# A change to a kernel

A Trainium2 kernel in raw Bass. Each change is traced through the code before it is run; then its result is given, and at the end why.

## The kernel

This version passes the check below. Parts that the changes do not touch are left out, as marked.

~~~python
import math
from contextlib import ExitStack
import numpy as np
import concourse.bass as bass
from concourse import mybir
P = 128
F = 96
# ... lines 8 to 13 stand in the diff
MSG_EPS = 1e-7
EPS = 1e-5
BIG = 1e38
HC = 8
PARTS = 3
AK = PARTS * PARTS * EDGE_DIM
SLOTS = 4
PACK = 4
REPEAT = 1024
NOW = 2
BATCH = 8
MATRICES = ["W0", "W_node", "W_src", "W_dst", "W_ef"]
BIAS = {"W0": 0}
CONVS = 4
COLUMNS = ["b_node", "g_node", "beta_node", "b_edge", "g_edge", "beta_edge", "b_msg", "g_msg", "beta_msg"]
SOFT, MESSAGE = range(2)
PASSES = [SOFT, MESSAGE]
def joints(n_edges):
    return math.ceil(edge_tiles(n_edges) / P)
def edge_tiles(n_edges):
    return RING * math.ceil(n_edges / (TE * RING))
def node_tiles(n_nodes):
    return GT * math.ceil(n_nodes / (P * GT))
def wait(eng, semaphore, value):
    if not (isinstance(value, int) and value <= 0):
        eng.wait_ge(semaphore, value)
class Chain:
    def __init__(self, eng, semaphore):
        self.eng, self.semaphore, self.base, self.n = eng, semaphore, 0, 0
# ... lines 43 to 46 left out
def build(nc, n_edges, x_in, chunk_last_in, node_rows_in, dst_cols_in, dst_before_in, dst_seq_in, src_cols_in, node_cols_in, next_row_in,
# ... lines 48 to 54 left out
    ET = edge_tiles(n_edges)
    EI = ET // RING
    EP = ET * TE
    NT = node_tiles(n_nodes)
    NG = NT // GT
# ... lines 60 to 64 left out
    CB = math.ceil(CN / P)
    assert CN <= P * HC
    EXT = joints(n_edges)
    KB = NT + EXT
    JOBS = EXT + NT
    assert n_nodes < NP and EXT == 2 and TE <= 2048 and JOBS == 51 and SLOTS == 4
    PARTS_F = PARTS * F
    PACKS = math.ceil(NT / PACK)
    SCATTERS = math.ceil(n_edges / P)
    EARLY = ET * NOW
    LATE = CN - EARLY
    BATCHES = math.ceil((SCATTERS - EARLY) / BATCH)
    assert LATE > 0 and SCATTERS > EARLY
    FIRST_ROUNDS = 7
    ROWS_DONE = [1 + math.ceil((min((i + 1) * P * CH, SCATTERS) - EARLY) / BATCH) for i in range(EXT)]
    assert ROWS_DONE[-1] == BATCHES + 1
    ctx = ExitStack()
    with ctx:
        def sb(name, shape, t=f32):
            return ctx.enter_context(nc.sbuf_tensor(name, shape, t))
        def dram(name, shape, t=f32):
            return nc.dram_tensor(name, shape, t, kind="Internal").ap()
        def sem(name):
            return ctx.enter_context(nc.semaphore(name))
        def ring_sems(name):
            return [sem(f"{name}{s}") for s in range(RING)]
        def sems(suffix, names):
            return {n: sem(f"{n}_{suffix}") for n in names.split()}
# ... lines 93 to 98 left out
        CELLS = JOBS * P * KB * P
        adj_all = dram("adj", [CELLS + (RING * NOW + LATE) * P, 1], f16)
        adj = adj_all[0:CELLS, :].rearrange("(t p c) a -> t p (c a)", p=P, c=KB * P)
# ... lines 102 to 106 left out
        soft_sums_t = soft_sums.rearrange("(t p c) f -> t p (c f)", p=P, c=CH)
        sums_t = sums.rearrange("(t p c) f -> t p (c f)", p=P, c=CH)
        flag_t = flag_dram.rearrange("(t e) -> t e", e=2 * TE)
        caps_t = caps_dram[1:EP + 1].rearrange("(t e) -> t e", e=2 * TE)
        def node_rows(table, g):
            return table.rearrange("(k p) f -> p k f", p=P)[:, bass.ds(g * GT, GT), :]
        gather_table = [relu_table, src_table]
        ident = sb("ident", [P, P])
        ones = sb("ones", [P, P])
        W = {n: sb(f"m_{n}", [F, F]) for n in MATRICES if n not in BIAS}
        W.update({n: sb(f"m_{n}", [F + 1, F]) for n in BIAS})
        col = {n: sb(f"c_{n}", [F, 1]) for n in COLUMNS}
        w_edge = sb("w_edge", [AK, F])
        w_edge_parts = sb("w_edge_parts", [AK, F], bf16)
        w_ef_scaled = sb("w_ef_scaled", [F, F])
        x_sb = sb("x_sb", [P, NT, F])
        hidden = sb("hidden", [P, NP])
        h_sb = hidden[:, 0:NT * F].rearrange("p (k f) -> p k f", f=F)
        node_feat = hidden[0:F, :]
        z_sb = hidden[:, 0:NT * F].rearrange("p (k f) -> p k f", f=F)
        end_row = sb("end_row", [P, NT], i32)
        dst_row = sb("dst_row", [P, NT], i32)
        first_rank = sb("first_rank", [1, CN], i32)
# ... lines 130 to 136 stand in the diff
            used = [0]
            def part(parts, width):
                used[0] += width
                assert used[0] <= tensor.shape[1], (used[0], tensor.shape)
                return tensor[0:parts, used[0] - width:used[0]]
            return part
        HALF_GROUPS = NG // 2
        ring = parts_of(area)
        src_rows = ring(P, RING * CH * F).rearrange("p (s c f) -> p s c f", s=RING, c=CH)
# ... lines 146 to 151 stand in the diff
        attr = sb("attr", [AK, RING, TE], bf16)
        dump = sb("dump", [F, GC])
        relu_dump = sb("relu_dump", [F, TE])
        second = sb("second", [P, 7680])
        early = sb("early", [P, KB * PARTS_F // 2])
        parts_of_y = [t[:, 0:KB * PARTS_F // 2].bitcast(bf16).rearrange("p (b c f) -> p b c f", c=PARTS, f=F)
                      for t in (early, second)]
        soft = parts_of(second)
        last_max = soft(F, 1 + RING * TE)
        caps = soft(F, RING * TE // 2).bitcast(bf16).rearrange("p (s e) -> p s e", s=RING)
        weight = soft(F, 2 * TE).rearrange("p (b e) -> p b e", b=2)
        weighted = soft(F, 2 * TE).rearrange("p (b e) -> p b e", b=2)
        message = parts_of(second)
        h_ring = message(F, 2 * TE).rearrange("p (b e) -> p b e", b=2)
        rank_hot = message(P, 2 * TE).rearrange("p (b e) -> p b e", b=2)
        keys = message(P, RING * TE).rearrange("p (b e) -> p b e", b=RING)
        same = message(P, CH * TE // 2).bitcast(bf16).rearrange("p (c e) -> p c e", c=CH)
        nodes = parts_of(second)
        grp, xg, res, sq, ng, dg = [nodes(P, GT * F).rearrange("p (k f) -> p k f", f=F) for _ in range(6)]
        fa, fx = nodes(F + 1, GC), nodes(F, GC)
        first = parts_of(area)
        seq_now, seq_before, seq_int = [first(P, SEQ).bitcast(i32) for _ in range(3)]
# ... lines 174 to 180 left out
        shared = KB * PARTS_F // 2 - CN
        src_cols = early[:, shared:].bitcast(i32)
        setup = parts_of(early[:, 0:shared])
        zeros = setup(P, KB * P // 4).bitcast(f16)
# ... lines 185 to 188 left out
        is_in = setup(P, GT * P).rearrange("p (k e) -> p k e", e=P)
        search_rows = [t.bitcast(i32).rearrange("p (k e) -> p k e", e=P) for t in (
            out_ring.rearrange("p s c f -> p (s c f)")[:, 0:HALF_GROUPS * GC],
            area[:, NT * 2 * F:NT * 2 * F + (NG - HALF_GROUPS) * GC])]
# ... lines 193 to 198 left out
        cells(P, KB * P // 4)
# ... lines 200 to 202 left out
        next_row, next_cols = sb("next_row", [P, ET], i32), sb("next_cols", [P, EXT], i32)
        joint_row, joint_block = sb("joint_row", [P, ET]), sb("joint_block", [P, EXT])
        joint_low, joint_tile = sb("joint_low", [P, EXT], i32), sb("joint_tile", [P, EXT], i32)
        joint_at, joint_cell = sb("joint_at", [P, EXT]), sb("joint_cell", [P, EXT], i32)
        tail = parts_of(area)
# ... lines 208 to 217 left out
        links = area[:, 2 * KB * P // 2:2 * KB * P // 2 + NT * EXT * P // 2].bitcast(f16)\
# ... lines 219 to 222 left out
        weigh = sb("weigh", [P, TE + (CH - 1) * P], bf16)
        early_cols = slice(0, (CH - 1) * P)
        own_cols = slice((CH - 1) * P, CH * P)
# ... lines 226 to 234 left out
        ef_sum, ef_sq = sb("ef_sum", [F, ET]), sb("ef_sq", [F, ET])
        mg_sum, mg_sq = sb("mg_sum", [F, ET]), sb("mg_sq", [F, ET])
        nd_sum, nd_sq = sb("nd_sum", [F, NG]), sb("nd_sq", [F, NG])
# ... lines 238 to 245 left out
        mean, rstd = sb("mean", [P, GT]), sb("rstd", [P, GT])
# ... lines 247 to 258 left out
        ps = ctx.enter_context(nc.psum_tensor("ps", [P, 8, 512], f32))
        def bank(b, parts=P, width=512):
            return ps[0:parts, b, 0:width]
        def projected_pack(b):
            return ps[:, 4 + 2 * b:6 + 2 * b, :].rearrange("p b (k n) -> p (b k) n", n=2 * P)
        DECAY_BANK = 4
        ROW_NUMBERS, WEIGHTS_BANK = 4, 5
        weigh_words = bank(WEIGHTS_BANK, P, (TE + (CH - 1) * P) // 2)
        weigh_ps = weigh_words.bitcast(bf16)
        def node_major(b):
            return ps[:, b:b + 2, :].rearrange("p b (k n) -> p (b k) n", n=P)
        def feature_major(b):
            return ps[0:F, b:b + 2, :].rearrange("p b n -> p (b n)")[:, 0:GC]
        weights_landed, x_landed = sem("weights_landed"), sem("x_landed")
        cols_landed, seq_landed = sem("cols_landed"), sem("seq_landed")
        pool_step, consts_made = sem("pool_step"), sem("consts_made")
        dve_step = sem("dve_step")
        flag_made = sem("flag_made")
        attr_in_landed, w_split = sem("attr_in_landed"), sem("w_split")
        attr_cast, attr_left = sem("attr_cast"), sem("attr_left")
        soft_stored, later_stored = sem("soft_stored"), sem("later_stored")
        WEIGHTS = len(MATRICES) + len(BIAS) + CONVS + len(COLUMNS)
        SOFT_STORES, LATER_STORES = 3 + 2 * PARTS, 2 + CB
        ranks_summed, ranks_made = sem("ranks_summed"), sem("ranks_made")
        starts_made = sem("starts_made")
# ... lines 284 to 290 stand in the diff
        coefs_made, ef_bias_summed = sem("coefs_made"), sem("ef_bias_summed")
        diags_made, rows_spread = sem("diags_made"), sem("rows_spread")
        idx_landed = sem("idx_landed")
# ... lines 294 to 300 stand in the diff
        ends_ready = sem("ends_ready")
        var_summed, rooted = sem("var_summed"), sem("rooted")
        coef_var_made, coef_rooted = sem("coef_var_made"), sem("coef_rooted")
        EDGE = "turned summed back copied"
        edge = [sems(f"e{p}", EDGE + {SOFT: " hid hrelu squared maxed scored parted expd weighed wrapped",
                                      MESSAGE: " hid hrelu squared relued placed counted"}[kind])
                for p, kind in enumerate(PASSES)]
        node = [sems(f"n{p}", "copied mixed normed kept taken"
                     + {SOFT: " prepared turned turned2 copied2 src_made src_kept dst_made dst_kept dst_stored stored nh_made"
                              " nh_kept nh_squared"}.get(kind, ""))
                for p, kind in enumerate(PASSES)]
        cells_in_landed, cells_made, joint_cells_made = sem("cells_in_landed"), sem("cells_made"), sem("joint_cells_made")
        keys_turned, keys_kept, keys_stored = sem("keys_turned"), sem("keys_kept"), sem("keys_stored")
        keys_landed = [sem(f"keys_landed{h}") for h in range(RING // 2)]
        zeros_made, adj_cleared, marked, redirected, joint_ones_made = (
            sem("zeros_made"), sem("adj_cleared"), sem("marked"), sem("redirected"), sem("joint_ones_made"))
        adj_made = [sem(f"adj_made{s}") for s in range(RING)]
        constants_kept = sem("constants_kept")
        late_redirected = sem("late_redirected")
        late_made, adj_ready = [sem(f"late_made{b}") for b in range(2)], sem("adj_ready")
        joint_landed, links_landed, linked = sem("joint_landed"), sem("links_landed"), sem("linked")
        held = sem("held")
        elsewhere_made = sem("elsewhere_made")
        slot_landed = [sem(f"slot_landed{s}") for s in range(SLOTS)]
        out_landed = [sem(f"out_landed{b}") for b in range(2)]
        conv = sems("conv", "summed_up reduced extended posted turned evicted projected zkept split kept centred rooted"
# ... lines 327 to 335 left out
        def over_tiles(eng, lead, lag=None):
            lead(0, 0)
            for u in range(EI):
                for s in range(RING):
                    if u * RING + s + 1 < ET:
# ... lines 341 to 353 left out
        def over_groups(eng, lead, lag, last=None, chain=None, steps=0, late=False):
# ... lines 355 to 359 left out
            with eng.Fori(1, NG - 1) as g:
# ... lines 361 to 369 left out
            if chain:
                chain.base, chain.n = start + steps * (NG - 1), 0
            lag(NG - 1)
            last(NG - 2)
            last(NG - 1)
# ... lines 375 to 377 left out
        def over_jobs(step, eng, chain=None, steps=0, jobs=JOBS, head=EXT + 1 + SLOTS):
            tail = jobs - SLOTS
            for j in range(head):
                step(j, j % SLOTS, j // SLOTS)
            start = chain.base + chain.n if chain else 0
            rounds = (tail - head) // SLOTS
            assert head + rounds * SLOTS == tail
            with eng.Fori(0, rounds) as u:
                if chain:
                    chain.base, chain.n = u * (SLOTS * steps) + start, 0
                for i in range(SLOTS):
                    step(u * SLOTS + (head + i), (head + i) % SLOTS, u + (head + i) // SLOTS)
                assert not chain or chain.n == SLOTS * steps, chain.n
            if chain:
                chain.base, chain.n = start + rounds * SLOTS * steps, 0
            for j in range(tail, jobs):
                step(j, j % SLOTS, j // SLOTS)
        def over_first_jobs(step, eng, between):
            head, tail = SLOTS + 1, NT - SLOTS
            for j in range(head):
                step(j, j % SLOTS, j // SLOTS)
            middle = head + FIRST_ROUNDS * SLOTS
            for at, rounds in ((head, FIRST_ROUNDS), (middle, (tail - middle) // SLOTS)):
                with eng.Fori(0, rounds) as u:
                    for i in range(at, at + SLOTS):
                        step(u * SLOTS + i, i % SLOTS, u + i // SLOTS)
                if at == head:
                    between()
            assert (tail - middle) % SLOTS == 0
            for j in range(tail, NT):
                step(j, j % SLOTS, j // SLOTS)
        def jobs_in_front(q):
            return NT + JOBS * (q - 1)
        def uses_of_slot(lane, q):
            return len(range(lane, NT, SLOTS)) + len(range(lane, JOBS, SLOTS)) * (q - 1) if q else 0
        def wait_for_tables(eng, p):
            if PASSES[p] == MESSAGE:
                eng.wait_ge(node[p - 1]["stored"], 16 * NG)
                eng.wait_ge(node[p - 1]["dst_stored"], 16 * NT)
        def norms_before(p):
            return NG * p
# ... lines 419 to 422 left out
        def _(sp):
# ... lines 424 to 462 left out
            for p, kind in enumerate(PASSES):
# ... lines 464 to 466 left out
                def load(u, h):
                    s = 2 * h
                    use, t, pair = p * EI + u, u * RING + s, u * (RING // 2) + h
                    one = bass.ds(pair, 1)
                    if kind == MESSAGE:
                        _, firsts = nc.values_load_multi_w_load_instructions(
                            first_rank[0:1, bass.ds(t * CH, 2 * CH)], engines=[mybir.EngineType.SP], min_val=0, max_val=NP,
                            skip_runtime_bounds_check_because="a count of runs, of which there are NP at most")
# ... lines 475 to 487 left out
                    else:
# ... lines 489 to 491 left out
                        wait(sp, e["turned"], t + 2 - RING)
                        sp.dma_start(ranks[:, s:s + 2, :].rearrange("p s e -> p (s e)"),
                                     ranks_t[one, :].to_broadcast([P, 2 * TE])).then_inc(ranks_landed[h], 16)
                        for c in range(2 * CH):
                            sp.dma_start(dst_rows[:, s + c // CH, c % CH, :], dst_table[bass.ds(firsts[c], P), :])\
                              .then_inc(window_landed[s + c // CH], 16)
# ... lines 498 to 501 left out
                if kind == SOFT:
                    for tile in range(EI, JOBS):
# ... lines 504 to 508 left out
                for u in range(1, EI):
# ... lines 510 to 522 left out
            sp.wait_ge(node[-1]["kept"], NG)
            def fill_first(j, lane, nth):
                if not (isinstance(j, int) and j < SLOTS):
                    sp.wait_ge(conv["summed_up"], j - (SLOTS - 1))
# ... lines 527 to 539 left out
            sp.dma_start(links, adj[0:NT, :, NT * P:KB * P].rearrange("t p (e n) -> p t e n", e=EXT)).then_inc(links_landed, 16)
            for q in range(1, CONVS):
                def fill(j, lane, nth):
                    if isinstance(j, int) and j < SLOTS:
                        if q > 1:
                            sp.wait_ge(conv["summed_up"], jobs_in_front(q) - (JOBS - 1 - lane) % SLOTS)
                        elif lane < EXT:
                            sp.wait_ge(conv["summed_up"], NT - (NT - 1 - lane) % SLOTS)
                        else:
                            sp.wait_ge(linked, EXT + NT)
                    else:
                        sp.wait_ge(conv["summed_up"], j + (jobs_in_front(q) - SLOTS + 1))
                    joint = isinstance(j, int) and j < EXT
                    at = NT + j if joint else j - EXT
                    width = NT if joint else KB
                    tile = adj[at, :, 0:width * P] if isinstance(at, int) else \
                        adj[bass.ds(at, 1), :, :].rearrange("a p c -> (a p) c")
# ... lines 557 to 561 left out
        def _(pool):
# ... lines 563 to 574 left out
            nc.gpsimd.memset(ident[:, :], 0.0)
# ... lines 576 to 580 left out
            nc.gpsimd.affine_select(out=ident[:, :], in_=ident[:, :], compare_op=ALU.not_equal, fill=1.0, base=0,
                                    pattern=[[-1, P]], channel_multiplier=1)
            nc.gpsimd.affine_select(out=shift, in_=shift, compare_op=ALU.not_equal, fill=1.0, base=1,
                                    pattern=[[-1, P]], channel_multiplier=1)
            chain.do(nc.gpsimd.affine_select(out=tri_bf[:, :], in_=tri_bf[:, :], compare_op=ALU.is_ge, fill=0.0, base=0,
                                             pattern=[[1, P]], channel_multiplier=-1))
            nc.gpsimd.affine_select(out=shift, in_=shift, compare_op=ALU.not_equal, fill=1.0, base=1 - P,
                                    pattern=[[-1, P]], channel_multiplier=1)
            nc.gpsimd.memset(tri_bf[0:1, :], 0.0).then_inc(consts_made, 1)
            nc.gpsimd.memset(zeros, 0.0).then_inc(zeros_made, 1)
            nc.gpsimd.memset(one_h[:, :], 1.0)
            nc.gpsimd.memset(weigh[:, early_cols], float(REPEAT))
            chain.do(nc.gpsimd.memset(weigh[:, CH * P - P:], 1.0))
            nc.gpsimd.affine_select(out=weigh[:, own_cols], in_=weigh[:, own_cols], compare_op=ALU.is_ge, fill=float(REPEAT),
                                    base=0, pattern=[[1, P]], channel_multiplier=-1)
            iota(iota_p[:, :], [[0, 1]], 1)
            nc.gpsimd.iota(elsewhere[:, :, :], pattern=[[P * NOW, RING], [P, NOW]], base=CELLS, channel_multiplier=1)
            nc.gpsimd.iota(joint_row[:, :], pattern=[[1, ET]], base=NP, channel_multiplier=0,
                           allow_small_or_imprecise_dtypes=True)
            nc.gpsimd.iota(joint_block[:, :], pattern=[[1, EXT]], base=NT, channel_multiplier=0,
                           allow_small_or_imprecise_dtypes=True).then_inc(consts_made, 1)
            pool.wait_ge(chunk_found, 1)
            for k in range(NT):
                g = k // GT
# ... lines 605 to 623 stand in the diff
                    for c in range(NOW):
                        pool.indirect_dma_start(
                            out=adj_all, out_offset=bass.IndirectOffsetOnAxis(ap=cell_ring[:, s, c:c + 1], axis=0),
                            in_=copies_ring[:, s, c:c + 1], in_offset=None).then_inc(adj_made[s], 16)
                if kind == SOFT:
                    pool.wait_ge(idx_landed, 16)
                    for t in range(ET):
                        gather(t)
                else:
                    pool.wait_ge(adj_cleared, 16 * 2 * JOBS)
                    for t in range(ET + 2):
                        if t < ET:
                            gather(t)
                        if t >= 3:
                            scatter(t - 3)
                    scatter(ET - 1)
                    pool.wait_ge(joint_cells_made, 1)
                    for i in range(EXT):
                        pool.indirect_dma_start(
                            out=adj_all, out_offset=bass.IndirectOffsetOnAxis(ap=joint_cell[:, i:i + 1], axis=0),
                            in_=one_h[:, :], in_offset=None).then_inc(joint_ones_made, 16)
                def ends_of(g):
                    groups = p * len(range(g % 2, NG, 2)) + g // 2 + 1
                    pool.wait_ge(ends_landed[g % 2], 16 * GT * groups)
                    pool.sem_inc(ends_ready, 1)
                pool.wait_ge(index_made, 1)
                for s in range(RING):
                    pool.wait_ge(sums_stored[s], 16 * EI * (p + 1))
                for g in range(NG):
                    for k in range(g * GT, (g + 1) * GT):
                        wide = 2 * F if kind == SOFT else F
                        pool.indirect_dma_start(out=ends[:, k, 0:wide], out_offset=None,
# ... lines 656 to 660 left out
                ends_of(NG - 1)
                if kind == MESSAGE:
# ... lines 663 to 667 left out
                    for s in range(RING):
                        pool.wait_ge(adj_made[s], 16 * NOW * EI)
                    pool.wait_ge(joint_ones_made, 16 * EXT)
                    pool.sem_inc(adj_ready, 1)
                    for i in range(BATCHES):
                        for c in range(i * BATCH, min((i + 1) * BATCH, SCATTERS - EARLY)):
                            pool.indirect_dma_start(
                                out=adj_all, out_offset=bass.IndirectOffsetOnAxis(ap=cell_late[:, c:c + 1], axis=0),
# ... lines 676 to 679 left out
                if kind == SOFT:
# ... lines 681 to 683 left out
                    for g in range(NG):
                        pool.wait_ge(n["dst_kept"], g + 1)
                        for k in range(GT):
                            at = dst_row[:, g * GT + k:g * GT + k + 1]
                            pool.indirect_dma_start(out=dst_table, out_offset=bass.IndirectOffsetOnAxis(ap=at, axis=0),
                                                    in_=dg[:, k, :], in_offset=None).then_inc(n["dst_stored"], 16)
        @block.tensor
        def _(pe):
# ... lines 692 to 700 left out
            for b in range(CB):
                m = min(P, CN - b * P)
                nc.tensor.matmul(ps[0:m, 4 + b // 4, (b % 4) * P:(b % 4 + 1) * P], starts[:, b * P:b * P + m], tri_bf[:, :],
                                 start=True, stop=True)
            for h in range(2):
                last = nc.tensor.matmul(bank(2 + h, 1, CN // 2), ones_bf[:, :], starts[:, h * CN // 2:(h + 1) * CN // 2],
                                        start=True, stop=True)
            last.then_inc(ranks_summed, 1)
            pe.wait_ge(summed_up_to, 1)
            nc.tensor.matmul(bank(7, P, NT), shift, up_to, start=True, stop=True).then_inc(shifted, 1)
            pe.wait_ge(deg_made, 1)
            pe.wait_ge(ranks_made, 1)
            nc.tensor.matmul(bank(3, P, NT), tri[:, :], has[:, :], start=True, stop=True)
            nc.tensor.matmul(bank(4, P, NT), ones[:, :], has[:, :], start=True, stop=True).then_inc(prefix_summed, 1)
            pe.wait_ge(soft_stored, 16 * SOFT_STORES)
            pe.wait_ge(weights_landed, 16 * WEIGHTS)
            for p, kind in enumerate(PASSES):
                e, n = edge[p], node[p]
                def project(u, s):
                    t = u * RING + s
                    wait(pe, attr_landed[s // 2], (p * EI + u + 1) * 16)
                    wait(pe, e["hrelu"], t - 1)
                    nc.tensor.matmul(bank(6 + s % 2, F), w_edge_parts[:, :], attr[:, s, :], start=True, stop=True)\
# ... lines 724 to 733 stand in the diff
                    wait(pe, e["hrelu"], t + 1)
# ... lines 735 to 746 stand in the diff
                def turn_back(u, s):
                    t = u * RING + s
                    wait(pe, e["summed"], t + 1)
                    wait(pe, e["copied"], t if kind == SOFT else t - 1)
                    for r, b in ((sum_ring, 2), (num_ring, 3)) if kind == SOFT else ((sum_ring, 2 + s % 2),):
                        for c in range(CH):
                            last = nc.tensor.transpose(ps[:, b, c * F:(c + 1) * F],
                                                       r[:, (s * CH + c) * P:(s * CH + c + 1) * P], ident[0:F, 0:F])
                    last.then_inc(e["back"], 1)
                def turn_and_project(u, s):
                    turn(u, s)
                    project(u, s)
                def score_and_turn_back(u, s):
                    score(u, s)
                    tile_before(turn_back, u, s)
                if kind == SOFT:
                    over_tiles(pe, turn_and_project, lambda u, s: two_before(turn_back, u, s))
                    for s in (RING - 2, RING - 1):
                        turn_back(EI - 1, s)
                elif kind == MESSAGE:
                    pe.wait_ge(coefs_made, 1)
                    nc.tensor.matmul(bank(2, F, 1), W["W_ef"][:, :], t_ef[:, :], start=True, stop=True)\
                      .then_inc(ef_bias_summed, 1)
                    over_tiles(pe, project, score_and_turn_back)
                    turn_back(EI - 1, RING - 1)
                    pe.wait_ge(e["counted"], ET)
                    pe.wait_ge(diags_made, 1)
                    pe.wait_ge(e["copied"], ET)
# ... lines 775 to 777 left out
                if kind == SOFT:
                    pe.wait_ge(cells_made, 1)
                    pe.wait_ge(e["hrelu"], ET)
                    for b in range(CB):
                        m = min(P, CN - b * P)
                        last = nc.tensor.transpose(ps[0:m, 6 + b // 4, (b % 4) * P:(b % 4 + 1) * P],
                                                   key[:, b * P:b * P + m].bitcast(f32), ident[:, :])
# ... lines 785 to 787 left out
                def turn_nodes(g):
# ... lines 789 to 791 left out
                    for k in range(GT):
                        last = nc.tensor.transpose(feature_major(0)[:, k * P:(k + 1) * P], grp[:, k, :], ident[:, :])
                    last.then_inc(n["turned"], 1)
                def mix(g):
                    pe.wait_ge(n["copied"], g + 1)
                    wait(pe, taken, g)
                    for k in range(GT):
# ... lines 799 to 801 left out
                def project_nodes(g):
                    pe.wait_ge(n["normed"], g + 1)
                    wait(pe, n["copied2"], g)
                    for k in range(GT):
                        last = nc.tensor.transpose(feature_major(2)[:, k * P:(k + 1) * P], ng[:, k, :], ident[:, :])
# ... lines 807 to 809 left out
                    for k in range(GT):
# ... lines 811 to 818 left out
                    for k in range(GT):
# ... lines 820 to 822 left out
                def turn_features(g):
                    pe.wait_ge(n["copied"], g + 1)
                    wait(pe, taken, g)
                    for k in range(GT):
                        last = nc.tensor.transpose(node_major(4)[:, k, 0:F], fx[:, k * P:(k + 1) * P], ident[0:F, 0:F])
# ... lines 828 to 832 left out
            def turn_into(q, k, b, source):
                wait(pe, conv["evicted"], two_back(q * NT, k))
                nc.tensor.transpose(bank(2 + b, F, P), source, ident[:, :]).then_inc(conv["turned"], 1)
# ... lines 836 to 841 left out
            def turn_pack(q, g, source_of):
                wait(pe, conv["evicted"], two_packs_back(q * NT, g))
                for k in pack_tiles(g):
                    at = k % PACK * P
                    last = nc.tensor.transpose(bank(2 + g % 2, F)[:, at:at + P], source_of(k), ident[:, :])
                last.then_inc(conv["turned"], len(pack_tiles(g)))
            def project_pack(q, g):
# ... lines 849 to 851 left out
                for k in pack_tiles(g):
                    at = k % PACK * P
                    last = nc.tensor.matmul(projected_pack(g % 2)[:, k % PACK, 0:2 * F], turned_pack[:, g % 2, at:at + P],
# ... lines 855 to 862 left out
            for g in range(PACKS + 1):
                if g < PACKS:
                    pe.wait_ge(node[-1]["kept"], (pack_end(0, g) - 1) // GT + 1)
# ... lines 866 to 891 left out
            def link_pack(g):
                wait(pe, conv["posted"], two_packs_back(0, g))
                for k in pack_tiles(g):
                    at = k % PACK * F
                    for e in range(EXT):
                        for c in range(PARTS):
                            last = nc.tensor.matmul(bank(g % 2)[:, at:at + F], links[:, k, e, :], y[:, NT + e, c, :],
# ... lines 899 to 908 left out
            for q in range(1, CONVS):
                y = parts_of_y[q % 2]
                turn_at, project_at = (28, 38) if q % 2 else (12, 26)
                def sum_up(j, lane, nth):
# ... lines 913 to 922 left out
                    for s in range(NT if joint else KB):
# ... lines 924 to 934 left out
                        last = nc.tensor.matmul(bank(b, P, PARTS_F), slots[:, lane, s, :],
                                                y[:, s, :, :].rearrange("p c f -> p (c f)"), start=s == 0,
                                                stop=s == (NT if joint else KB) - 1)
# ... lines 938 to 940 left out
        def _(act):
# ... lines 942 to 953 left out
            act.dma_start(next_row[:, :], next_row_in.to_broadcast([P, ET])).then_inc(cells_in_landed, 16)
# ... lines 955 to 960 left out
            for p, kind in enumerate(PASSES):
# ... lines 962 to 978 left out
                def copy_back(u, s):
                    use, t = p * EI + u, u * RING + s
                    wait(act, e["back"], t + 1)
                    wait(act, sums_stored[s], use * 16)
                    if kind == SOFT:
                        for half, b in ((0, 2), (1, 3)):
                            last = nc.scalar.activation(out_ring[:, s, :, half * F:(half + 1) * F],
                                                        bank(b, P, CH * F).rearrange("p (c f) -> p c f", f=F), ACT.Copy)
# ... lines 987 to 990 left out
                    else:
                        o = out_ring[:, s, 0:CH // 2, :].rearrange("p c f -> p (c f)")
                        nc.scalar.activation(o, bank(2 + s % 2, P, CH * F), ACT.Copy).then_inc(e["copied"], 1)
# ... lines 994 to 1008 left out
                def relu_features(u, s):
                    t = u * RING + s
                    wait(act, e["hid"], t + 1)
                    wait(act, e["turned"], t - 1)
                    nc.scalar.activation(h_ring[:, s % 2, :], bank(6 + s % 2, F), ACT.Relu, bias=col["b_edge"][:, :])\
                      .then_inc(e["hrelu"], 1)
                def relu_message(u, s):
                    t = u * RING + s
                    wait(act, e["turned"], t + 1)
# ... lines 1018 to 1020 left out
                if kind == SOFT:
                    over_tiles(act, soften, lambda u, s: two_before(copy_back, u, s))
                    for s in (RING - 2, RING - 1):
                        copy_back(EI - 1, s)
                elif kind == MESSAGE:
# ... lines 1026 to 1029 left out
                    copy_back(EI - 1, RING - 1)
# ... lines 1031 to 1041 left out
                def copy_turned(g):
                    wait(act, n["mixed"], g)
                    act.wait_ge(n["turned"], g + 1)
# ... lines 1045 to 1049 left out
                def keep_sources(g):
                    act.wait_ge(n["src_made"], g + 1)
                    wait(act, n["stored"], g * 16)
                    nc.scalar.activation(xg, node_major(6)[:, 0:GT, 0:F], ACT.Copy).then_inc(n["src_kept"], 1)
# ... lines 1054 to 1074 left out
                if kind == SOFT:
                    over_groups(act, copy_turned, root_and_features, late=True)
                    for step in (copy_result, keep_sources, node_features):
                        step(NG - 1)
                else:
                    over_groups(act, norm_features, root_and_keep)
            def evict_into(q, k, b):
                act.wait_ge(conv["turned"], k + (q * NT + 1))
# ... lines 1083 to 1089 left out
            def evict_pack(q, g):
                act.wait_ge(conv["turned"], pack_end(q * NT, g))
# ... lines 1092 to 1136 left out
        def _(dve):
            v = nc.vector
            chain = Chain(dve, dve_step)
            def every(t, g):
                return of_group(t, g).unsqueeze(2).to_broadcast([P, GT, F])
            def by_feature(r):
                return r[:, :].unsqueeze(1).to_broadcast([P, GT, F])
# ... lines 1144 to 1172 left out
            v.tensor_scalar(cap16, flag8, 2.0 * BIG, -BIG, ALU.mult, ALU.add).then_inc(flag_made, 1)
            for t in (ef_sum, ef_sq, mg_sum, mg_sq):
                v.memset(t[:, :], 0.0)
            dve.wait_ge(attr_in_landed, 32)
            chain.do(v.tensor_copy(w_part[0][:, :], w_edge[:, :]))
            chain.do(v.tensor_tensor(w_rest[:, :], w_edge[:, :], w_part[0][:, :], ALU.subtract))
            chain.do(v.tensor_copy(w_part[1][:, :], w_rest[:, :]))
            chain.do(v.tensor_tensor(w_rest[:, :], w_rest[:, :], w_part[1][:, :], ALU.subtract))
            v.tensor_copy(w_part[2][:, :], w_rest[:, :]).then_inc(w_split, 1)
            dve.wait_ge(cols_landed, 32)
            v.tensor_tensor(starts[:, :], seq_int, before_int, ALU.not_equal).then_inc(starts_made, 1)
            dve.wait_ge(ranks_summed, 1)
            for b in range(CB):
                m = min(P, CN - b * P)
                v.tensor_copy(rank8[0:m, b, :], ps[0:m, 4 + b // 4, (b % 4) * P:(b % 4 + 1) * P])
            for h in range(2):
                chain.do(v.tensor_copy(started[:, h * CN // 2:(h + 1) * CN // 2], bank(2 + h, 1, CN // 2)))
            now = running[:, :]
            chain.do(v.tensor_tensor_scan(out=now, data0=started, data1=started, initial=0.0, op0=ALU.add, op1=ALU.bypass))
            chain.do(v.tensor_tensor(now, now, started, ALU.subtract))
            chain.do(v.tensor_tensor(now, now, starts[0:1, :], ALU.add))
            chain.do(v.tensor_scalar(now, now, -1.0, None, ALU.add))
# ... lines 1195 to 1201 stand in the diff
            v.scalar_tensor_tensor(up_to, chunk_f, float(P), within, ALU.mult, ALU.add).then_inc(summed_up_to, 1)
            dve.wait_ge(summed_up_to, 1)
            chain.do(v.tensor_scalar(end_f[:, :], up_to, -1.0, 0.0, ALU.add, ALU.max))
            dve.wait_ge(shifted, 1)
            chain.do(v.tensor_tensor(deg[:, :], up_to, bank(7, P, NT), ALU.subtract))
            v.tensor_copy(deg[0:1, 0:1], up_to[0:1, 0:1])
            chain.do(v.tensor_tensor(deg[0:1, 1:NT], up_to[0:1, 1:NT], bank(7, 1, NT - 1), ALU.subtract))
            chain.do(v.tensor_scalar(tile_ready[:, :], bank(7, 1, NT), float(EARLY * P), float(BATCH * P - 1 - EARLY * P),
                                     ALU.max, ALU.add))
            chain.do(v.tensor_scalar(tile_ready[:, :], tile_ready[:, :], (BATCH * P).bit_length() - 1, None,
                                     ALU.logical_shift_right))
            chain.do(v.tensor_scalar(tile_ready[:, :], tile_ready[:, :], 1.0, float(BATCHES + 1), ALU.add, ALU.min))
            v.tensor_scalar(has[:, :], deg[:, :], 1.0, None, ALU.min).then_inc(deg_made, 1)
            dve.wait_ge(deg_made, 1)
            chain.do(v.tensor_scalar(rdeg[:, :], deg[:, :], 1.0, None, ALU.max))
            chain.do(v.reciprocal(rdeg[:, :], rdeg[:, :]))
            chain.do(v.tensor_tensor(rdeg[:, :], rdeg[:, :], has[:, :], ALU.mult))
            chain.do(v.tensor_copy(end_i[:, :], end_f[:, :]))
            chain.do(v.tensor_scalar(end_j[:, :], end_i[:, :], P - 1, CH // 2, ALU.bitwise_and, ALU.logical_shift_left))
            chain.do(v.tensor_scalar(end_row[:, :], end_i[:, :], 7, CH - 1, ALU.logical_shift_right, ALU.bitwise_and))
            chain.do(v.tensor_tensor(end_j[:, :], end_j[:, :], end_row[:, :], ALU.bitwise_or))
            chain.do(v.tensor_scalar(end_i[:, :], end_i[:, :], 9, 9, ALU.logical_shift_right, ALU.logical_shift_left))
# ... lines 1224 to 1241 left out
            def cells_of_edges():
# ... lines 1243 to 1246 left out
                by_tile = lambda t: t.rearrange("p (t c) -> p t c", c=CH)
                spread = lambda t: t.unsqueeze(2).to_broadcast([P, ET, CH])
# ... lines 1249 to 1259 left out
                chain.do(v.scalar_tensor_tensor(node_cols, w1, float(KB), src_block, ALU.mult, ALU.add))
# ... lines 1261 to 1266 left out
                chain.do(v.scalar_tensor_tensor(joint_tile[:, :], joint_at[:, :], float(KB), joint_block[:, :], ALU.mult, ALU.add))
# ... lines 1268 to 1270 left out
                for b in range(0, CB, 4):
                    n = min(4, CB - b)
                    whole_blocks = n if (b + n) * P <= CN else n - 1
                    chain.do(v.tensor_copy(key_rows[:, b:b + whole_blocks, :].rearrange("p b n -> p (b n)"),
                                           ps[:, 6 + b // 4, 0:whole_blocks * P]))
                m = CN - (CB - 1) * P
                v.tensor_copy(key_rows[0:m, CB - 1, :], ps[0:m, 6 + (CB - 1) // 4, (CB - 1) % 4 * P:((CB - 1) % 4 + 1) * P])\
# ... lines 1278 to 1290 left out
            for p, kind in enumerate(PASSES):
                e, n = edge[p], node[p]
                wait_for_tables(dve, p)
                def start_from_zero():
                    at = RING * TE - 1
                    chain.do(v.memset(sum_ring[:, at:at + 1], 0.0))
                    if kind == SOFT:
                        chain.do(v.memset(num_ring[:, at:at + 1], 0.0))
                        chain.do(v.memset(last_max[:, 0:1], -BIG))
                def last_of(r, s):
                    at = s * TE - 1 if s else RING * TE - 1
                    return r[:, at:at + 1]
                def slot(r, s):
                    return r[:, s * TE:(s + 1) * TE]
                def place(u, s):
                    t = u * RING + s
                    wait(dve, ranks_landed[s // 2], (u + 1) * 16)
                    wait(dve, e["turned"], t - 1)
                    v.tensor_tensor(rank_hot[:, s % 2, :], ranks[:, s, :], bank(ROW_NUMBERS), ALU.is_equal)\
                     .then_inc(e["placed"], 1)
                def count_copies(u, s):
# ... lines 1312 to 1314 left out
                    for c in range(CH):
                        around = weigh_ps[:, (CH - 1 - c) * P:(CH - 1 - c) * P + TE]
                        last = v.scalar_tensor_tensor(same[:, c, :], keys[:, s, :], key[:, bass.ds(t * CH + c, 1)].bitcast(f32),
                                                      around, ALU.is_equal, ALU.mult,
                                                      accum_out=copies[:, bass.ds(t * CH + c, 1)])
# ... lines 1320 to 1336 left out
                def scan(u, s):
                    t = u * RING + s
                    wait(dve, e["squared"] if kind == MESSAGE else e["turned"], t + 1)
                    wait(dve, flags_landed[s // 2], (p * EI + u + 1) * 16)
# ... lines 1341 to 1345 left out
                def running_max(u, s):
                    t, b = u * RING + s, s % 2
                    wait(dve, e["turned"], t + 1)
                    wait(dve, flags_landed[s // 2], (p * EI + u + 1) * 16)
# ... lines 1350 to 1369 left out
                if kind == MESSAGE:
                    dve.wait_ge(edge[0]["squared"], ET)
                    norm_coefs(1, ef_sum[:, :], ef_sq[:, :], n_edges, col["g_edge"], col["beta_edge"], s_ef, t_ef)
                    v.tensor_scalar(w_ef_scaled[:, :], W["W_ef"][:, :], s_ef[:, :], None, ALU.mult).then_inc(coefs_made, 1)
                    dve.wait_ge(node[0]["nh_squared"], NG)
# ... lines 1375 to 1384 left out
                elif kind == MESSAGE:
                    over_tiles(dve, place_and_redirect, scan)
                    dve.wait_ge(elsewhere_made, 1)
                    for s in range(RING):
                        dve.wait_ge(sums_stored[s], 16 * EI * (p + 1))
# ... lines 1390 to 1396 left out
                else:
                    chain.do(v.memset(turned_in[F:F + 1, :, :], 1.0))
                    chain.do(v.memset(turned_pack[F:F + 1, :, :], 1.0))
                    dve.wait_ge(e["squared"], ET)
                    norm_coefs(3, mg_sum[:, :], mg_sq[:, :], n_edges, col["g_msg"], col["beta_msg"], s_mg, t_mg)
                    v.tensor_scalar(diag_s[:, :], ident[0:F, 0:F], s_mg[:, :], None, ALU.mult)
                    v.tensor_scalar(diag_t[:, :], ident[0:F, 0:F], t_mg[:, :], None, ALU.mult).then_inc(diags_made, 1)
# ... lines 1404 to 1406 left out
                mixed = node_major(4)[:, 0:GT, 0:F]
# ... lines 1408 to 1413 left out
                def layer_norm(g):
                    chain.do(v.reduce_sum(mean[:, :], res, axis=X))
                    chain.do(v.tensor_scalar(mean[:, :], mean[:, :], 1.0 / F, None, ALU.mult))
                    chain.do(v.tensor_tensor(res, res, mean[:, :].unsqueeze(2).to_broadcast([P, GT, F]), ALU.subtract))
# ... lines 1418 to 1422 left out
                    v.tensor_tensor(ng, res, rstd[:, :].unsqueeze(2).to_broadcast([P, GT, F]), ALU.mult)\
                     .then_inc(n["normed"], 1)
                def soft_prepare(g):
                    dve.wait_ge(ends_ready, p * NG + g + 1)
                    e_g = ends[:, bass.ds(g * GT, GT), :]
# ... lines 1428 to 1431 left out
                    wait(dve, n["turned"], g)
# ... lines 1433 to 1439 left out
                def keep_destinations(g):
                    dve.wait_ge(n["dst_made"], g + 1)
                    wait(dve, n["dst_stored"], g * 16 * GT)
                    v.tensor_copy(dg, node_major(6)[:, 0:GT, 0:F]).then_inc(n["dst_kept"], 1)
                def join(g):
                    dve.wait_ge(ends_ready, p * NG + g + 1)
                    wait(dve, n["normed"], g)
                    chain.do(v.tensor_tensor(res, ends[:, bass.ds(g * GT, GT), 0:F], every(has, g), ALU.mult))
# ... lines 1448 to 1496 left out
            def extend(i):
                dve.wait_ge(linked, i + 1)
                dve.wait_ge(held, NT if i else SLOTS + 1 + FIRST_ROUNDS * SLOTS)
# ... lines 1500 to 1506 left out
            def post_pack(g):
                dve.wait_ge(linked, pack_end(EXT, g))
                wait(dve, conv["turned"], two_packs_back(NT, g))
# ... lines 1510 to 1519 left out
            for q in range(1, CONVS):
                def finish(j, lane, nth):
# ... lines 1522 to 1531 left out
                    if q < CONVS - 1:
                        wait(dve, conv["turned"], two_back((q + 1) * NT, k))
                    if q == 1:
                        wait(dve, conv["kept"], k - 1)
                    if q == CONVS - 1:
                        if isinstance(k, int) and k < 2:
                            dve.wait_ge(conv["turned"], (q + 1) * NT)
# ... lines 1539 to 1556 left out
                    if q == 2:
                        dve.wait_ge(conv["turned"], k + ((q + 1) * NT + 1))
# ... lines 1559 to 1613 left out
~~~

## The check

Each version is built for the chip and then run in the instruction-level simulator with its race detector on. The run must end, and the outputs must be finite and agree with the reference within bounds. A version can fail by a data race, a semaphore race, a deadlock, NaN or inf, wrong values, a read of memory that it has not written, or a refusal by the build. The simulator fills memory that was never written with NaN and refuses most reads of bytes that still belong to an earlier tile.

## Change 1, to the kernel above

~~~diff
--- before.py
+++ after.py
@@ -8,6 +8,7 @@
 CH = 4
 TE = CH * P
 RING = 4
+AHEAD = 8
 GT = 7
 GC = GT * P
 EDGE_DIM = 4
@@ -130,7 +131,7 @@
         deg, has, rdeg = sb("deg", [P, NT]), sb("has", [P, NT]), sb("rdeg", [P, NT])
         def of_group(t, g):
             return t[:, bass.ds(g * GT, GT)]
-        area = sb("area", [P, max(NT * 2 * F, 2 * RING * (TE + CH * F), SLOTS * KB * P // 2)])
+        area = sb("area", [P, max(NT * 2 * F, 2 * RING * TE + (RING + AHEAD) * CH * F, SLOTS * KB * P // 2)])
         slots = area[:, 0:SLOTS * KB * P // 2].bitcast(f16).rearrange("p (s b n) -> p s b n", s=SLOTS, n=P)
         ends = area[:, 0:NT * 2 * F].rearrange("p (k f) -> p k f", f=2 * F)
         def parts_of(tensor):
@@ -146,6 +147,10 @@
         sum_ring = ring(F, RING * TE)
         num_ring = ring(F, RING * TE)
         dst_rows = ring(P, RING * CH * F).rearrange("p (s c f) -> p s c f", s=RING, c=CH)
+        more_rows = ring(P, (AHEAD - RING) * CH * F).rearrange("p (s c f) -> p s c f", c=CH, f=F)
+        def source_rows(t):
+            s = t % AHEAD
+            return src_rows[:, s, :, :] if s < RING else more_rows[:, s - RING, :, :]
         out_ring = sb("out_ring", [P, RING, CH, 2 * F])
         ranks = sb("ranks", [P, RING, TE], i8)
         flags = sb("flags", [F, RING, TE], i8)
@@ -284,7 +289,11 @@
         lasts_landed, lasts_ready, lasts_summed, chunk_found = (
             sem("lasts_landed"), sem("lasts_ready"), sem("lasts_summed"),
             sem("chunk_found"))
-        rows_landed = [sem(f"rows_landed{h}") for h in range(math.ceil(NG / 2))]
+        rows_gathered = [sem(f"rows_gathered{h}") for h in range(AHEAD)]
+        FOUND = [16 * GT * min(2, NG - 2 * h) if 2 * h < NG else 0 for h in range(AHEAD)]
+        def rows_by(p, t):
+            h = t % AHEAD
+            return FOUND[h] + 16 * CH * (p * len(range(h, ET, AHEAD)) + t // AHEAD + 1)
         summed_up_to, shifted, deg_made, prefix_summed = (
             sem("summed_up_to"), sem("shifted"), sem("deg_made"), sem("prefix_summed"))
         index_made, relu_made = sem("index_made"), sem("relu_made")
@@ -294,7 +303,6 @@
         flags_landed, attr_landed, ranks_landed = [
             [sem(f"{name}{h}") for h in range(RING // 2)]
             for name in ("flags_landed", "attr_landed", "ranks_landed")]
-        src_gathered = ring_sems("src_gathered")
         window_landed = ring_sems("window_landed")
         sums_stored = ring_sems("sums_stored")
         ends_landed = [sem(f"ends_landed{b}") for b in range(2)]
@@ -605,19 +613,21 @@
                 rows, at = (search_rows[0], k) if g < HALF_GROUPS else (search_rows[1], k - HALF_GROUPS * GT)
                 pool.indirect_dma_start(out=rows[:, at, :], out_offset=None, in_=node_rows_in,
                                         in_offset=bass.IndirectOffsetOnAxis(ap=chunk_i[:, k:k + 1], axis=0))\
-                    .then_inc(rows_landed[g // 2], 16)
+                    .then_inc(rows_gathered[g // 2], 16)
             for p, kind in enumerate(PASSES):
                 e, n = edge[p], node[p]
                 if p == 0:
                     pool.wait_ge(soft_stored, 16 * SOFT_STORES)
                 wait_for_tables(pool, p)
                 def gather(t):
-                    s = t % RING
-                    wait(pool, e["turned"], t - RING + 1)
+                    s = t % AHEAD
+                    if p == 0 and t < AHEAD:
+                        wait(pool, rows_gathered[s], FOUND[s])
+                    wait(pool, e["turned"], t - AHEAD + 1)
                     for c in range(t * CH, (t + 1) * CH):
-                        pool.indirect_dma_start(out=src_rows[:, s, c % CH, :], out_offset=None, in_=gather_table[p],
+                        pool.indirect_dma_start(out=source_rows(t)[:, c % CH, :], out_offset=None, in_=gather_table[p],
                                                 in_offset=bass.IndirectOffsetOnAxis(ap=src_cols[:, c:c + 1], axis=0))\
-                            .then_inc(src_gathered[s], 16)
+                            .then_inc(rows_gathered[s], 16)
                 def scatter(t):
                     s = t % RING
                     pool.wait_ge(redirected, t + 1)
@@ -724,10 +734,10 @@
                       .then_inc(e["hid"], 1)
                 def turn(u, s):
                     t = u * RING + s
-                    wait(pe, src_gathered[s], (p * EI + u + 1) * 16 * CH)
+                    wait(pe, rows_gathered[t % AHEAD], rows_by(p, t))
                     wait(pe, e["weighed"] if kind == SOFT else e["summed"], t - 1)
                     for c in range(CH):
-                        last = nc.tensor.transpose(ps[0:F, s % 2, c * P:(c + 1) * P], src_rows[:, s, c, :], ident[:, :])
+                        last = nc.tensor.transpose(ps[0:F, s % 2, c * P:(c + 1) * P], source_rows(t)[:, c, :], ident[:, :])
                     last.then_inc(e["turned"], 1)
                 def score(u, s):
                     t = u * RING + s
@@ -735,12 +745,12 @@
                     wait(pe, e["summed"], t - 1)
                     wait(pe, e["squared"], t - 1)
                     nc.tensor.matmul(bank(s % 2, F), w_ef_scaled[:, :], h_ring[:, s % 2, :], start=True, stop=False)
-                    wait(pe, src_gathered[s], (p * EI + u + 1) * 16 * CH)
+                    wait(pe, rows_gathered[t % AHEAD], rows_by(p, t))
                     wait(pe, window_landed[s], (u + 1) * 16 * CH)
                     wait(pe, e["placed"], t + 1)
                     for c in range(CH):
                         at = slice(c * P, (c + 1) * P)
-                        nc.tensor.matmul(ps[0:F, s % 2, at], src_rows[:, s, c, :], ident[:, :], start=False, stop=False)
+                        nc.tensor.matmul(ps[0:F, s % 2, at], source_rows(t)[:, c, :], ident[:, :], start=False, stop=False)
                         last = nc.tensor.matmul(ps[0:F, s % 2, at], dst_rows[:, s, c, :], rank_hot[:, s % 2, at],
                                                 start=False, stop=c == CH - 1)
                     last.then_inc(e["turned"], 1)
@@ -1195,7 +1205,7 @@
             v.tensor_copy(first_rank[:, :], now).then_inc(ranks_made, 1)
             for g in range(NG):
                 rows, at = (search_rows[0], g) if g < HALF_GROUPS else (search_rows[1], g - HALF_GROUPS)
-                dve.wait_ge(rows_landed[g // 2], 16 * GT * min(2, NG - g // 2 * 2))
+                dve.wait_ge(rows_gathered[g // 2], FOUND[g // 2])
                 chain.do(v.tensor_tensor(is_in, rows[:, at * GT:(at + 1) * GT, :],
                                          of_group(node_number, g).unsqueeze(2).to_broadcast([P, GT, P]), ALU.is_le))
                 chain.do(v.reduce_sum(of_group(within, g), is_in, axis=X))
~~~

### Trace

1. Hunks in order.
- `AHEAD = 8` is a new constant.
- `area` takes a new middle term in its `max`.
- `more_rows` is a new carve of `area`, and `source_rows(t)` picks one of eight slots from `src_rows` and `more_rows`.
- `rows_landed` (one semaphore per two groups) becomes eight `rows_gathered`, with `FOUND` and `rows_by` as count helpers.
- `src_gathered` (four semaphores) goes.
- The Pool search gather increments `rows_gathered[g // 2]`.
- Pool `gather` uses slot `t % AHEAD`, a first-round wait on `FOUND`, and a looser wait on `turned`.
- TensorE `turn` and `score` wait on `rows_by(p, t)` and read `source_rows(t)`.
- VectorE's search loop waits on `rows_gathered[g // 2]` for `FOUND[g // 2]`.

2. Sizes. `JOBS == 51` and `EXT == 2` give NT = 49, NG = 7, KB = 51. The `max` terms are 49*192 = 9408, 2*4*512 + 12*4*96 = 8704, and 4*51*64 = 13056. The old middle term was 7168, so `area` keeps 13056 words and SBUF does not grow. The ring carve runs: `src_rows` 0..1536, `sum_ring` 1536..3584, `num_ring` 3584..5632, `dst_rows` 5632..7168, `more_rows` 7168..8704. The assertion in `part` holds at 8704. `more_rows` splits 1536 words into s = 4, c = 4, f = 96, and `s - RING` runs 0..3.

3. Are all indices Python integers, as a list index needs? `over_tiles` has `for u in range(EI)` and `for s in range(RING)`, and Pool uses `for t in range(ET)` or `range(ET + 2)`. So `t % AHEAD`, the list lookups and the integer test hold. A transpose or matmul operand `source_rows(t)[:, c, :]` is [128, 96] in SBUF at partition 0, as before. Its legality does not change.

4. Semaphore count: 4 `rows_landed` plus 4 `src_gathered` go, 8 `rows_gathered` come. The total does not move. All printed uses of the two old names are replaced.

5. `FOUND` by hand: h = 0, 1, 2 gives 16*7*2 = 224; h = 3 gives 16*7*1 = 112; h = 4..7 gives 0. Group g increments index g // 2, so indices 0..3 receive 14, 14, 14 and 7 DMAs of 16. These agree exactly. VectorE waits on `FOUND[g // 2]`, which is the old expression's value for each g.

6. `rows_by` by hand. `range(h, ET, AHEAD)` counts the uses of slot h in one pass, and ET need only be a multiple of 4. For illustration with ET = 196: h = 0..3 has 25 uses, h = 4..7 has 24. Tile 0 of pass 0 waits for 224 + 64 = 288; tile 8 for 352; tile 4 for 64; tile 195 (slot 3) for 112 + 64*25 = 1712. Pass 1 tile 3 waits for 112 + 64*26 = 1776, and slot 3 stands at 1712 after pass 0. Tile 4 of pass 1 waits for 64*25 = 1600, and its slot stands at 1536. The odd half-round is counted properly.

7. Can different increments meet one wait? Search DMAs and edge gathers share slots 0..3. The DMA page of the Trainium skill warns that two DMAs in flight on one semaphore let a partial count pass. Here `if p == 0 and t < AHEAD: wait(pool, rows_gathered[s], FOUND[s])` stands before the first edge gather, so every search increment has landed before a new one is issued. VectorE may test for 224 after the value has climbed to 288, but only the search increments lift it to 224. Within one slot, tile t+8 waits `turned >= t + 1`, and tile t's transpose fired that only after `rows_by(p, t)`. Hence two tiles' gathers never overlap on one semaphore. The four DMAs of one tile are waited on as a full set.

8. Slot reuse for data. Pool writes slot t % 8 for tile t after `wait(pool, e["turned"], t - AHEAD + 1)`. At t = 7 the wait is for 0 and drops; at t = 8 it is for 1, meaning tile 0 has been read; at t = 100 it is for 93, meaning tile 92, the same slot's last reader, is done. TensorE's matmuls complete in program order, and the increment sits on the last transpose or matmul. In `score`, the last matmul is the one after the last read of `source_rows`. Closed.

9. Between passes, gathers 0..7 of pass 1 have no `turned` wait. `wait_for_tables(pool, 1)` waits for all of pass 0's `stored` and `dst_stored`, which stand behind all seven groups of node work and so behind the reads of `ends` and the older tiles' transposes. `ends` covers area 0..9408, including `more_rows`. In the other direction, `ends` is gathered after `sums_stored[s]` reaches `16 * EI * (p + 1)` for every s, which needs every tile to have been turned and copied. The extra four slots get the same cover.

10. Does the search buffer overlap? `search_rows[1]` starts at 9408 and runs 4*896 words to 12992; `more_rows` ends at 8704. The other half is in `out_ring`. `links` begins at 6528 and `slots` at 0, but their loads stand after `sp.wait_ge(node[-1]["kept"], NG)`. No conflict there.

11. Setup views: `first = parts_of(area)` puts `seq_now`, `seq_before`, `seq_int` at the bottom, 3*SEQ words, and lines 174 to 180 are left out. Could a setup tensor at 7168..8704 still be live when gathers 4..7 write? Before the change those gathers needed `turned` 1..4, which sat behind TensorE's `deg_made` and `ranks_made` waits. Now they stand only behind `chunk_found`, the search landing, `soft_stored` and `idx_landed`, as gathers 0..3 always did. Of the printed `first` tensors, `seq_int` is read for `starts`, ahead of the `rank8` copies; SEQ is not printed, and whether anything else reaches past word 7168 is not printed either. No printed line makes a conflict; this stays open.

12. Other waits Pool loses. In MESSAGE, Pool issues `gather(t)` then `scatter(t - 3)`. The scatter waits on `redirected` itself and its slots use `t % RING`, untouched. Gather t waits for `turned` t-7, which needs only tiles already gathered, so no cycle forms. In the first round, Pool's wait on `FOUND` concerns DMAs already issued by Pool itself, so it ends without another engine.

13. Forecast: counts, slots and reuse are exact through both passes and through an ET not divisible by 8. No fault is found on printed lines. The riskiest new access is the early write of gathers 4..7 into `area` 7168..8704: against `ends` it is closed by `wait_for_tables(pool, p)` and the `sums_stored` waits, and against setup tensors it rests on unseen carving. The version is expected to pass; the remaining risk is a data race with a setup view.

Verdict before the run: it passes the check (chance of passing: 78 in 100).

### Result

The version passed the check. It also gave the right result on a Trainium2 chip.

## Why change 1 passed

A near version failed with a semaphore race:

~~~text
SemaphoreRace: Pool (I-7719) increments semaphore 121:rows_gathered0 from 224 to 240 and is not ordered after DVE (I-35802)'s wait for it >= 224, which can be met by Pool (I-7570) (incremented it to 16), Pool (I-7573) (incremented it to 32), Pool (I-7576) (incremented it to 48), Pool (I-7579) (incremented it to 64), Pool (I-7582) (incremented it to 80), Pool (I-7585) (incremented it to 96), Pool (I-7588) (incremented it to 112), Pool (I-7591) (incremented it to 128), Pool (I-7594) (incremented it to 144), Pool (I-7597) (incremented it to 160), Pool (I-7600) (incremented it to 176), Pool (I-7603) (incremented it to 192), Pool (I-7606) (incremented it to 208), Pool (I-7609) (incremented it to  [cut]
~~~

From that version to this one (the hunks that bear on the fault; 3 others are left out):

~~~diff
--- before.py
+++ after.py
@@ -618,7 +622,9 @@
                 def gather(t):
                     s = t % AHEAD
+                    if p == 0 and t < AHEAD:
+                        wait(pool, rows_gathered[s], FOUND[s])
                     wait(pool, e["turned"], t - AHEAD + 1)
                     for c in range(t * CH, (t + 1) * CH):
-                        pool.indirect_dma_start(out=src_rows[:, s, c % CH, :], out_offset=None, in_=gather_table[p],
+                        pool.indirect_dma_start(out=source_rows(t)[:, c % CH, :], out_offset=None, in_=gather_table[p],
                                                 in_offset=bass.IndirectOffsetOnAxis(ap=src_cols[:, c:c + 1], axis=0))\
                             .then_inc(rows_gathered[s], 16)
~~~

The easiest place to break is the shared semaphore `rows_gathered[0..3]`, which now counts both the search gathers and the edge gathers. VectorE waits on `rows_gathered[g // 2]` for `FOUND[g // 2]`, which is 224 for index 0: 14 search DMAs of 16.

In the near version Pool had no wait for the search count between the search gathers and the first edge gather on that semaphore; waits such as those on `soft_stored` and `idx_landed` are on other semaphores. The message shows Pool (I-7719) raising `rows_gathered0` from 224 to 240, "not ordered after" VectorE's wait for 224, and lists Pool increments (16, 32, 48 and on) that can meet it. I-7719 is likely an edge gather, since 224 is the whole search count; the message does not name its line. With both kinds in flight, an edge DMA's increments could stand in for a search DMA still landing. The DMA page of the skill gives the rule: two DMAs in flight on one semaphore let a wait pass before the first has landed.

The passing version adds `if p == 0 and t < AHEAD: wait(pool, rows_gathered[s], FOUND[s])` before the edge gathers are issued. The full search count is then in before Pool issues an edge DMA on that semaphore, so 224 can come only from search DMAs. Later rounds of each pass are held by `wait(pool, e["turned"], t - AHEAD + 1)`.

The near version also differs in where the slots lie (`more_rows`); the message says nothing about that.

The trace in hindsight. Step 7 decided it: it quoted the `FOUND` wait and gave the reason that the near version's run bears out. The recounts hold: 224, 224, 224, 112 for `FOUND`; 8704 words for the ring; 1712 and 1776 for slot 3 under the illustrative ET of 196.

A clause of step 11 proves false: gathers 0..3 did not always stand behind the search landing, since the old `gather` had no wait on `rows_landed`; the `FOUND` wait is new, and the near version failed for want of it. Step 11 rested on left-out lines (`SEQ` and the further `first` carves) and left open whether gathers 4..7 could overwrite a setup view; the pass settles that for the simulator's detector, and the chip run gave the right result. Step 9 leaned on left-out node-stage lines for the chain from `stored` back to the reads of `ends`; the result agrees with it.

To carry over. When two groups of DMAs are put on one semaphore and a wait counts only the first group, check that the second group's issue is ordered after the first group's full count, as by a wait on the issuing engine, or after each wait that counts the first group; another engine's wait for that same count does not by itself order the issue.
